# A change to a kernel

A Trainium2 kernel in Tile. Each change is traced through the code before it is run; then its result is given, and at the end why.

## The kernel

This version passes the check below.

~~~python
from collections import deque, namedtuple
from contextlib import ExitStack
import concourse.bass as bass
import concourse.tile as tile
from concourse import mybir
from concourse.bass import ts
from concourse.masks import make_identity
from concourse._compat import with_exitstack
FP = mybir.dt.float32
BF = mybir.dt.bfloat16
I32 = mybir.dt.int32
AF = mybir.ActivationFunctionType
ALU = mybir.AluOpType
AX = mybir.AxisListType
PSUM = bass.MemoryType.PSUM
P = 128
QB = 512
SUPPRESS = 20.0
EPS = 1e-5
Piece = namedtuple("Piece", "run cost shared", defaults=(True,))
def spans(total, step):
    return [(a, min(step, total - a)) for a in range(0, total, step)]
@with_exitstack
def tile_cross_attention_stack(ctx: ExitStack, tc: tile.TileContext, t: dict, out: bass.AP):
    nc = tc.nc
    x, cond = t["x"], t["ctx_2048"]
    _, S, C = x.shape
    _, T, CT = cond.shape
    NQ = S // P
    NC = C // P
    NCT = CT // P
    NB = S // QB
    QT = QB // P
    TCH = spans(T, P)
    NT = len(TCH)
    TBK = spans(T, 512)
    NK = len(TBK)
    TAIL, NTAIL = TBK[-1]
    masked_names = ["L0_xattn_", "L2_xattn_", "L3_xattn_"]
    NP = 22
    LAST_ADDED = 6
    const = ctx.enter_context(tc.tile_pool(name="const", bufs=1))
    weights = ctx.enter_context(tc.tile_pool(name="weights", bufs=2))
    heads = ctx.enter_context(tc.tile_pool(name="heads", bufs=2))
    probs = ctx.enter_context(tc.tile_pool(name="probs", bufs=NP))
    work = ctx.enter_context(tc.tile_pool(name="work", bufs=2))
    small = ctx.enter_context(tc.tile_pool(name="small", bufs=2))
    dram = ctx.enter_context(tc.tile_pool(name="dram", bufs=1, space=bass.MemoryType.DRAM))
    ps_o = ctx.enter_context(tc.tile_pool(name="ps_o", bufs=1, space=PSUM))
    ps_m = ctx.enter_context(tc.tile_pool(name="ps_m", bufs=1, space=PSUM))
    scores_pools = ctx.enter_context(ExitStack())
    ident = const.tile([P, P], FP, name="ident")
    make_identity(nc, ident)
    ones = const.tile([P, P], FP, name="ones")
    nc.vector.memset(ones, 1.0)
    class Scores:
        turn = 0
        def by_pairs(self):
            scores_pools.close()
            self.pairs = scores_pools.enter_context(tc.tile_pool(name="ps_s", bufs=2, space=PSUM))
            self.third = scores_pools.enter_context(tc.tile_pool(name="ps_b", bufs=1, space=PSUM))
            self.banks = None
        def singly(self):
            scores_pools.close()
            self.pairs = self.third = None
            self.banks = scores_pools.enter_context(tc.tile_pool(name="ps_t", bufs=6, space=PSUM))
        def pair(self, shape=(2, QB)):
            return self.pairs.tile([P, *shape], FP, name="s")
        def b(self):
            return self.third.tile([P, 2, QB], FP, name="b")
        def heads(self, three):
            if self.banks:
                return [self.banks.tile([P, 1, QB], FP, name="t") for _ in range(2)]
            self.turn += 1
            return [self.b() if three and self.turn % 3 == 0 else self.pair()]
    psum = Scores()
    psum.by_pairs()
    xs = const.tile([P, NB, NC, QB], FP, name="xs")
    xT_dram = [dram.tile([NB, P, NC, QB], FP, name=f"xT{l}") for l in range(4)]
    ctxT_dram = dram.tile([P, NCT, T], FP, name="ctxT")
    NL = len(masked_names)
    NTOK = 4 * NL
    def token_numbers():
        idx = const.tile([P, NTOK], I32, name="tok_idx")
        for l, name in enumerate(masked_names):
            for s, which, queue in ((0, "A", nc.sync), (2, "B", nc.scalar)):
                queue.dma_start(
                    out=idx[:, 4 * l + s : 4 * l + s + 2],
                    in_=t[name + "token_indices_" + which]
                    .rearrange("(o s) -> o s", o=1).to_broadcast((P, 2)),
                )
        tok = const.tile([P, NTOK], FP, name="tok")
        nc.vector.tensor_copy(tok, idx)
        wrap = small.tile([P, NTOK], FP, name="wrap", bufs=1)
        nc.vector.tensor_scalar(wrap, tok, 0.0, float(T), ALU.is_lt, ALU.mult)
        nc.vector.tensor_tensor(tok, tok, wrap, ALU.add)
        return tok
    def key_order(tok):
        N = NT + NTAIL
        pos = probs.tile([P, N], FP, name="p")
        nc.gpsimd.iota(
            pos[:, :NT], pattern=[[P, NT]], base=0, channel_multiplier=1,
            allow_small_or_imprecise_dtypes=True,
        )
        nc.gpsimd.iota(
            pos[:, NT:], pattern=[[1, NTAIL]], base=TAIL, channel_multiplier=0,
            allow_small_or_imprecise_dtypes=True,
        )
        square = [P, NTOK, NTOK]
        def across(v):
            return v.rearrange("p (j o) -> p j o", o=1).to_broadcast(square)
        def along(v):
            return v.rearrange("p (o i) -> p o i", o=1).to_broadcast(square)
        before = probs.tile(square, FP, name="p")
        nc.gpsimd.memset(before, 1.0)
        nc.gpsimd.affine_select(
            before, before, pattern=[[1, NTOK], [-1, NTOK]], compare_op=ALU.is_gt, fill=0.0,
            base=0, channel_multiplier=0,
        )
        pair = probs.tile(square, FP, name="p")
        first = const.tile([P, NTOK], FP, name="first")
        keep = small.tile([P, NTOK], FP, name="keep", bufs=1)
        nc.vector.tensor_tensor(pair, across(tok), along(tok), ALU.is_equal)
        nc.vector.tensor_tensor(pair, pair, before, ALU.mult)
        nc.vector.tensor_reduce(first, pair, AX.X, ALU.max)
        nc.vector.tensor_scalar(first, first, 0.0, None, ALU.is_equal)
        nc.vector.scalar_tensor_tensor(first, tok, 0.0, first, ALU.is_ge, ALU.mult)
        nc.vector.scalar_tensor_tensor(first, tok, float(T), first, ALU.is_lt, ALU.mult)
        rank = const.tile([P, NTOK], FP, name="rank")
        nc.vector.tensor_tensor(pair, along(tok), across(tok), ALU.is_lt)
        nc.vector.tensor_tensor(pair, pair, along(first), ALU.mult)
        nc.vector.tensor_reduce(rank, pair, AX.X, ALU.add)
        count = small.tile([P, 1], FP, name="count", bufs=1)
        nc.vector.tensor_reduce(count, first, AX.X, ALU.add)
        where = small.tile([P, NTOK], FP, name="where", bufs=1)
        nc.vector.tensor_tensor(where, tok, rank, ALU.subtract)
        nc.vector.tensor_tensor(where, where, first, ALU.mult)
        nc.vector.tensor_scalar(keep, first, -4.0 * T, 4.0 * T, ALU.mult, ALU.add)
        nc.vector.tensor_tensor(where, where, keep, ALU.add)
        mine = small.tile([P, NTOK], FP, name="mine", bufs=1)
        nc.vector.tensor_tensor(mine, tok, first, ALU.mult)
        src = const.tile([P, N], FP, name="src")
        def sources(a, b):
            n = b - a
            wide = [P, n, NTOK]
            def tokens_of(v):
                return v.rearrange("p (o j) -> p o j", o=1).to_broadcast(wide)
            def at_positions(v):
                return v.rearrange("p (n o) -> p n o", o=1).to_broadcast(wide)
            test = probs.tile(wide, FP, name="p")
            spec = probs.tile([P, n], FP, name="p")
            place = probs.tile([P, n], FP, name="p")
            to, at = src[:, a:b], pos[:, a:b]
            nc.vector.tensor_tensor(test, at_positions(at), tokens_of(where), ALU.is_ge)
            nc.vector.tensor_reduce(to, test, AX.X, ALU.add)
            nc.vector.tensor_tensor(to, to, at, ALU.add)
            nc.vector.tensor_scalar(place, at, count, float(T), ALU.add, ALU.subtract)
            nc.vector.scalar_tensor_tensor(to, place, 0.0, to, ALU.is_lt, ALU.mult)
            nc.vector.tensor_tensor(test, at_positions(place), tokens_of(rank), ALU.is_equal)
            nc.vector.tensor_tensor(test, test, tokens_of(mine), ALU.mult)
            nc.vector.tensor_reduce(spec, test, AX.X, ALU.add)
            nc.vector.tensor_tensor(to, to, spec, ALU.add)
        rows = const.tile([P, NT], I32, name="src_rows")
        sources(0, NT)
        nc.vector.tensor_copy(rows, src[:, :NT])
        return rows, src[:, NT:], lambda: sources(NT, N)
    def width(c):
        return sum(m for _, m in TCH[c : c + 2])
    def context_slice(c, held):
        a = TCH[c][0]
        n = width(c)
        ct = work.tile([P, NCT, 2 * P], FP, name="ct", bufs=3)
        nc.sync.dma_start(out=ct[:, :, :n], in_=ctxT_dram[:, :, a : a + n])
        held[c] = lambda k: ct[:, k, :n]
    def gather(c):
        rows = probs.tile([P, 2, CT], FP, name="p")
        for d, (_, m) in enumerate(TCH[c : c + 2]):
            nc.gpsimd.indirect_dma_start(
                out=rows[:m, d, :], out_offset=None, in_=cond[0],
                in_offset=bass.IndirectOffsetOnAxis(ap=src_rows[:m, c + d : c + d + 1], axis=0),
            )
        return rows
    def first_context_slice(c, rows):
        ct = work.tile([P, NCT, 2 * P], FP, name="ct", bufs=3)
        pt = psum.b().rearrange("p d (k j) -> p d k j", j=P)
        chunks = TCH[c : c + 2]
        for d, (_, m) in enumerate(chunks):
            for k in range(NCT):
                nc.tensor.transpose(pt[:, d, k, :m], rows[:m, d, ts(k, P)], ident[:m, :m])
        a, n, m = TCH[c][0], width(c), chunks[0][1]
        nc.scalar.copy(
            ct[:, :, :n].rearrange("p k (d j) -> p d k j", j=m), pt[:, : len(chunks), :, :m]
        )
        nc.sync.dma_start(out=ctxT_dram[:, :, a : a + n], in_=ct[:, :, :n])
        return lambda k: ct[:, k, :n]
    RA, RB, RE = 0, 3, 6
    HALVES = (0, 64)
    tail_keys = [const.tile([P, NTAIL], BF, name=f"tail_keys{l}") for l in range(NL)]
    bias_rows = const.tile([P, S], BF, name="bias_rows")
    def three_parts(src, shape, put):
        rest = src
        for i in range(2):
            part = small.tile([P, *shape], BF, name=f"part{i}")
            nc.vector.tensor_copy(part, rest)
            nc.vector.tensor_copy(put(i), part)
            less = small.tile([P, *shape], FP, name=f"less{i}")
            nc.vector.tensor_tensor(less, rest, part, ALU.subtract)
            rest = less
        nc.vector.tensor_copy(put(2), rest)
    def masks_parts():
        masks = probs.tile([P, 2, NQ], FP, name="p")
        with nc.allow_non_contiguous_dma(reason="2048 values of a mask, once"):
            nc.sync.dma_start(out=masks[:, 0, :], in_=t["mask_S_fk1"].rearrange("(n p) -> p n", p=P))
            nc.sync.dma_start(out=masks[:, 1, :], in_=t["mask_S_fk0"].rearrange("(n p) -> p n", p=P))
        parts = const.tile([P, 6, NQ], FP, name="mask_parts")
        def make():
            nc.vector.tensor_scalar(masks, masks, -1.0, 1.0, ALU.mult, ALU.add)
            nc.vector.tensor_scalar(masks, masks, -SUPPRESS, None, ALU.mult)
            for m in range(2):
                three_parts(masks[:, m, :], [NQ], lambda i: parts[:, 3 * m + i, :])
        return parts, make
    def bias_rows_of(b):
        bias_cols = probs.tile([P, QT, P], FP, name="p")
        nc.gpsimd.memset(bias_cols, 0.0)
        for h in HALVES:
            nc.gpsimd.tensor_copy(
                bias_cols[:, :, h + RA : h + RE],
                mask_parts[:, :, b * QT : (b + 1) * QT].rearrange("p r q -> p q r"),
            )
        def transposed():
            pt = ps_m.tile([P, QT, P], FP, name="pm")
            for q in range(QT):
                nc.tensor.transpose(pt[:, q, :], bias_cols[:, q, :], ident)
            nc.vector.tensor_copy(bias_rows[:, ts(b, QB)], pt.rearrange("p a b -> p (a b)"))
        return Piece(transposed, 0.5)
    row_of = const.tile([P, 2], FP, name="row_of")
    for j, (r0, r1) in enumerate(((RA, RB), (RB, RE))):
        for h in HALVES:
            nc.vector.tensor_reduce(
                row_of[h : h + 64, j : j + 1], ident[h : h + 64, h + r0 : h + r1], AX.X, ALU.add
            )
    def token_marks(l):
        marks = probs.tile([P, 2, NTAIL], FP, name="p")
        for to, j in ((0, 0), (1, 2)):
            nc.vector.tensor_scalar(
                marks[:, to, :], src_tail, tok[:, 4 * l + j : 4 * l + j + 1], None,
                ALU.is_equal,
            )
            nc.vector.scalar_tensor_tensor(
                marks[:, to, :], src_tail, tok[:, 4 * l + j + 1 : 4 * l + j + 2],
                marks[:, to, :], ALU.is_equal, ALU.max,
            )
        only = probs.tile([P, NTAIL], FP, name="p")
        nc.vector.tensor_tensor(only, marks[:, 0, :], marks[:, 1, :], ALU.is_gt)
        nc.vector.tensor_scalar(tail_keys[l], only, row_of[:, 0:1], None, ALU.mult)
        nc.vector.scalar_tensor_tensor(
            tail_keys[l], marks[:, 1, :], row_of[:, 1:2], tail_keys[l], ALU.mult, ALU.add
        )
    QUARTERS = (0, 32, 64, 96)
    bo_of = []
    normw = const.tile([P, NC], FP, name="normw")
    den_rows = const.tile([P, 4], FP, name="den_rows")
    one_row = const.tile([P, 1], FP, name="one_row")
    sel = const.tile([64, 4, 4, 32], FP, name="sel")
    def small_constants():
        with nc.allow_non_contiguous_dma(reason="columns of 256 values"):
            for name in masked_names:
                bo_of.append(const.tile([P, NC], FP, name="bo_" + name))
                nc.gpsimd.dma_start(out=bo_of[-1], in_=t[name + "bo"].rearrange("(k p) -> p k", p=P))
            nc.gpsimd.dma_start(out=normw, in_=t["L1_xattn_norm_w"].rearrange("(k p) -> p k", p=P))
        nc.gpsimd.memset(sel, 0.0)
        for h, r in enumerate(QUARTERS):
            nc.gpsimd.tensor_copy(den_rows[:, h : h + 1], ident[:, r + 16 : r + 17])
            nc.gpsimd.tensor_copy(
                sel[:, :, h, :16], ident[:64, :64].rearrange("p (g d) -> p g d", d=16)
            )
        nc.vector.tensor_reduce(one_row, den_rows, AX.X, ALU.add)
    factors = dram.tile([NB, P, QT], FP, name="factors")
    def two_values(v, wv, c, ct):
        f = wv.shape[2]
        chunks = TCH[c : c + 2]
        m = chunks[0][1]
        pv = ps_m.tile([P, QB // P, P], FP, name="pm")
        for d, (_, md) in enumerate(chunks):
            for k in range(NCT):
                nc.tensor.matmul(
                    pv[:md, d, :f], ct(k)[:, d * P : d * P + md], wv[:, k, :],
                    start=(k == 0), stop=(k == NCT - 1),
                )
        nc.scalar.copy(v[:m, c : c + len(chunks), :], pv[:m, : len(chunks), :f])
    class Block:
        pass
    class Masked:
        BLOCKS, HEADS = 8, 2
        SUBS = [(0, 1)]
        def __init__(self, l):
            self.l, self.name = l, masked_names[l]
        def load(self, n):
            u = Block()
            u.layer, u.n = self, n
            u.kT = u.v = None
            u.wq = weights.tile([P, NC, P], FP, name="wq")
            u.wk = weights.tile([P, NCT, P], FP, name="wk", bufs=1)
            u.wv = weights.tile([P, NCT, P], FP, name="wv", bufs=1)
            for to, w in ((u.wq, "Wq"), (u.wk, "Wk"), (u.wv, "Wv")):
                nc.sync.dma_start(
                    out=to,
                    in_=t[self.name + w][:, ts(n, P)].rearrange("(k p) f -> p k f", p=P),
                )
            return u
        def load_wo(self, u):
            u.wo = weights.tile([P, C], FP, name="wo")
            nc.sync.dma_start(out=u.wo, in_=t[self.name + "Wo"][ts(u.n, P), :])
        def projections(self, u):
            def keys(c, ct):
                if u.kT is None:
                    u.kT = heads.tile([P, T], FP, name="kT")
                a, n = TCH[c][0], width(c)
                pk = ps_m.tile([P, QB], FP, name="pm")[:, :n]
                for k in range(NCT):
                    nc.tensor.matmul(pk, u.wk[:, k, :], ct(k), start=(k == 0), stop=(k == NCT - 1))
                nc.scalar.copy(u.kT[:, a : a + n], pk)
            def values(c, ct):
                if u.v is None:
                    u.v = heads.tile([P, NT, P], FP, name="v")
                two_values(u.v, u.wv, c, ct)
            return keys, values
        def own_keys(self, u):
            return []
        def own_values(self, u):
            return []
        def query_pieces(self, unit):
            xt = unit.transposed_x()
            def queries():
                unit.q = heads.tile([P, QB], FP, name="q", bufs=3)
                pq = ps_m.tile([P, QB], FP, name="pm")
                for k in range(NC):
                    nc.tensor.matmul(
                        pq, unit.u.wq[:, k, :], xt[:, k, :], start=(k == 0), stop=(k == NC - 1)
                    )
                nc.scalar.mul(unit.q, pq, 64 ** -0.5)
            return [(11, Piece(queries, 2.0))]
    class Grouped:
        BLOCKS = 4
        SUBS = [(0, 1, 2, 3)]
        name = "L1_xattn_"
        ks = vs = None
        def load(self, n):
            u = Block()
            u.layer, u.n = self, n
            u.kT = u.v = None
            if n == 0:
                self.wk = weights.tile([P, NCT, 64], FP, name="wk", bufs=1)
                self.wv = weights.tile([P, NCT, 64], FP, name="wv", bufs=1)
                for to, w in ((self.wk, "wk"), (self.wv, "wv")):
                    nc.sync.dma_start(
                        out=to, in_=t[self.name + w].rearrange("(k p) f -> p k f", p=P)
                    )
            u.wq = weights.tile([P, NC, 4, 32], FP, name="wq")
            nc.gpsimd.memset(u.wq, 0.0)
            with nc.allow_non_contiguous_dma(reason="16 columns of a head at a time"):
                for k in range(NC):
                    nc.sync.dma_start(
                        out=u.wq[:, k, :, :16],
                        in_=t[self.name + "wq"][ts(k, P), ts(n, 64)].rearrange(
                            "p (h d) -> p h d", d=16
                        ),
                    )
            for k in range(NC):
                nc.gpsimd.tensor_scalar(
                    u.wq[:, k], u.wq[:, k], normw[:, k : k + 1], None, ALU.mult
                )
            return u
        def load_wo(self, u):
            u.wo = weights.tile([P, C], FP, name="wo")
            nc.gpsimd.memset(u.wo, 0.0)
            for h, r in enumerate(QUARTERS):
                nc.sync.dma_start(
                    out=u.wo[r : r + 16, :],
                    in_=t[self.name + "wo"][64 * u.n + 16 * h : 64 * u.n + 16 * h + 16, :],
                )
        def projections(self, u):
            if u.n:
                return None
            def keys(c, ct):
                if self.ks is None:
                    self.ks = heads.tile([64, T], FP, name="ks", bufs=1)
                a, n = TCH[c][0], width(c)
                pk = ps_m.tile([P, QB], FP, name="pm")[:64, :n]
                for k in range(NCT):
                    nc.tensor.matmul(
                        pk, self.wk[:, k, :], ct(k), start=(k == 0), stop=(k == NCT - 1)
                    )
                nc.scalar.copy(self.ks[:, a : a + n], pk)
            def values(c, ct):
                if self.vs is None:
                    self.vs = heads.tile([P, NT, 64], FP, name="vs", bufs=1)
                two_values(self.vs, self.wv, c, ct)
            return keys, values
        def own_keys(self, u):
            def spread(a, n):
                if u.kT is None:
                    u.kT = heads.tile([P, T], FP, name="kT")
                pk = ps_m.tile([P, QB], FP, name="pm")[:, :n]
                nc.tensor.matmul(
                    pk, sel[:, u.n].rearrange("p h d -> p (h d)"), self.ks[:, a : a + n],
                    start=True, stop=True,
                )
                nc.scalar.activation(u.kT[:, a : a + n], pk, AF.Identity, bias=one_row)
            return [Piece(lambda a=a, n=n: spread(a, n), n / 512) for a, n in TBK]
        def own_values(self, u):
            def spread():
                u.v = heads.tile([P, NT, 32], FP, name="v")
                nc.gpsimd.memset(u.v, 0.0)
                nc.gpsimd.memset(u.v[:, :, 16:17], 1.0)
                for c0, n, m in ((0, NT - 1, P), (NT - 1, 1, TCH[-1][1])):
                    nc.gpsimd.tensor_copy(
                        u.v[:m, c0 : c0 + n, :16], self.vs[:m, c0 : c0 + n, ts(u.n, 16)]
                    )
            return [Piece(spread, 0.0)]
        def query_pieces(self, unit):
            xt = unit.transposed_x()
            factor = work.tile([P, QB], FP, name="factor")
            src = factors[unit.b].rearrange("p q -> (p q)").rearrange("(o n) -> o n", o=1)
            nc.sync.dma_start(out=factor, in_=src.to_broadcast((P, QB)))
            def queries():
                unit.q = heads.tile([P, QB], FP, name="q", bufs=3)
                pq = ps_m.tile([P, QB], FP, name="pm")
                for k in range(NC):
                    nc.tensor.matmul(
                        pq, unit.u.wq[:, k].rearrange("p h d -> p (h d)"), xt[:, k, :],
                        start=(k == 0), stop=(k == NC - 1),
                    )
                nc.vector.tensor_tensor(unit.q, pq, factor, ALU.mult)
            return [(7, Piece(queries, 2.0))]
    layers = [Masked(0), Grouped(), Masked(1), Masked(2)]
    def first_x(b):
        pt = psum.pair()
        for k in range(NC):
            for q in range(QT):
                nc.tensor.transpose(pt[:, k, ts(q, P)], x_rows[b][:, q, ts(k, P)], ident)
        nc.scalar.copy(xs[:, b], pt)
    def keep(l, b):
        nc.sync.dma_start(out=xT_dram[l][b], in_=xs[:, b])
    def norm_factors(l, b):
        held = {}
        def squares():
            held["x"] = work.tile([P, NC, QB], FP, name="xT")
            nc.scalar.activation(held["x"], xs[:, b], AF.Square)
        def rms():
            pt = ps_m.tile([P, QT], FP, name="pm")
            for q in range(QT):
                for k in range(NC):
                    nc.tensor.matmul(
                        pt[:, q : q + 1], held["x"][:, k, columns(q)], ones[:, :1],
                        start=(k == 0), stop=(k == NC - 1),
                    )
            by = small.tile([P, QT], FP, name="rms")
            nc.vector.tensor_scalar(by, pt, 16.0 / C, 16.0 * EPS, ALU.mult, ALU.add)
            nc.scalar.activation(by, by, AF.Sqrt)
            nc.vector.reciprocal(by, by)
            with nc.allow_non_contiguous_dma(reason="512 values, four at a time"):
                nc.sync.dma_start(out=factors[b], in_=by)
        return [
            (11, Piece(lambda: keep(l, b), 0.0)), (11, Piece(squares, 0.0)),
            (12, Piece(rms, 1.5)),
        ]
    def rows_of_x(b):
        pt = psum.pair((QT, C))
        for q in range(QT):
            for k in range(NC):
                nc.tensor.transpose(pt[:, q, ts(k, P)], xs[:, b, k, ts(q, P)], ident)
        x_rows_of[b] = work.tile([P, QT, C], FP, name="ct", bufs=3)
        nc.scalar.copy(x_rows_of[b], pt)
    x_rows_of = {}
    def rows_out(b, rows, q, n):
        nc.sync.dma_start(
            out=out[0, b * QB + q * P : b * QB + (q + n) * P, :].rearrange(
                "(n p) c -> p n c", p=P
            ),
            in_=rows[:, q : q + n, :],
        )
    def columns(q):
        return slice(q, QB, QT)
    def on_all_partitions(cols, to):
        n = cols.shape[1]
        rows = dram.tile([4, P, QT], FP, name="cols", bufs=4)[:n]
        with nc.allow_non_contiguous_dma(reason="1024 values, four at a time"):
            nc.sync.dma_start(out=rows.rearrange("h p q -> p h q"), in_=cols)
        for tile_, heads_ in to:
            src = rows[heads_].rearrange("(o h) p q -> o (h p q)", o=1)
            nc.sync.dma_start(out=tile_, in_=src.to_broadcast(tile_.shape))
    class Unit:
        def __init__(self, l, u, b, sub):
            self.l, self.u, self.b, self.sub = l, u, b, sub
            self.layer = u.layer
            self.pair = self.layer.SUBS[sub]
            self.masked = isinstance(self.layer, Masked)
            self.p = [None] * NT
            self.final = self.l == len(layers) - 1 and u.n == self.layer.BLOCKS - 1
            self.very_last = self.final and b == NB - 1
            self.added = LAST_ADDED if self.very_last else NT
        def rows(self, h):
            size = P // len(self.pair)
            return slice(size * h, size * h + size)
        def transposed_x(self):
            if self.masked and self.u.n == 0:
                return xs[:, self.b]
            xt = work.tile([P, NC, QB], FP, name="xT")
            nc.sync.dma_start(out=xt, in_=xT_dram[self.l][self.b])
            return xt
        def masked_scores(self, c):
            a, m = TCH[c]
            s = psum.pair()
            for h in range(2):
                r = self.rows(h)
                nc.tensor.matmul(
                    s[:m, h, :], self.u.kT[r, a : a + m], self.q[r, :],
                    start=True, stop=(a != TAIL),
                )
            if a == TAIL:
                for h in range(2):
                    r = self.rows(h)
                    nc.tensor.matmul(
                        s[:m, h, :], tail_keys[self.layer.l][r, :], bias_rows[r, ts(self.b, QB)],
                        start=False, stop=True,
                    )
            p = self.p[c] = probs.tile([P, 2, QB], FP, name="p")
            nc.scalar.copy(p[:m], s[:m])
            if c == 1:
                self.top = work.tile([P, 2, QB], FP, name="top", bufs=1)
                nc.vector.tensor_tensor(self.top, s, self.p[0], ALU.max)
            elif c:
                nc.vector.tensor_tensor(self.top[:m], s[:m], self.top[:m], ALU.max)
        def row_maxima(self, i, h, s):
            full = QT * (NK - 1)
            r = self.rows(h)
            if i < full:
                q, k = divmod(i, NK - 1)
                todo = [(q, *TBK[k], 0)]
            else:
                todo = [(q, TAIL, NTAIL, q * NTAIL) for q in range(QT)]
            for q, a, n, at in todo:
                nc.tensor.matmul(
                    s[:, at : at + n], self.q[r, columns(q)], self.u.kT[r, a : a + n],
                    start=True, stop=True,
                )
                yield
        def row_maximum(self, i, h, s):
            if i == 0 and h == 2:
                self.top = small.tile([P, 4, QT, NK], FP, name="row_top")
            of = slice(h, h + s.shape[1])
            q, k = divmod(i, NK - 1)
            if q < QT:
                nc.vector.tensor_reduce(self.top[:, of, q, k : k + 1], s, AX.X, ALU.max)
            else:
                nc.vector.tensor_reduce(
                    self.top[:, of, :, NK - 1],
                    s[:, :, : QT * NTAIL].rearrange("p h (q k) -> p h q k", k=NTAIL),
                    AX.X, ALU.max,
                )
        def maxima(self):
            ntop = small.tile([P, len(self.pair), QT], FP, name="ntop")
            if self.masked:
                pt = psum.pair((2, QT, P))
                for h in range(2):
                    for q in range(QT):
                        nc.tensor.transpose(pt[:, h, q, :], self.top[:, h, columns(q)], ident)
                nc.vector.tensor_reduce(ntop, pt, AX.X, ALU.max, negate=True)
                self.spread = work.tile([P, 2, QB], FP, name="spread", bufs=1)
                on_all_partitions(
                    ntop, [(self.spread.rearrange("n h q -> n (h q)"), slice(0, 2))]
                )
            else:
                nc.vector.tensor_reduce(ntop, self.top, AX.X, ALU.max, negate=True)
                on_all_partitions(
                    ntop,
                    [(self.q[r + 16 : r + 17, :], slice(h, h + 1)) for h, r in enumerate(QUARTERS)],
                )
        def maxima_spread(self):
            self.less = psum.b()
            nc.scalar.copy(self.less, self.spread)
        def subtract(self, c):
            m = TCH[c][1]
            nc.vector.tensor_tensor(self.p[c][:m], self.p[c][:m], self.less[:m], ALU.add)
        def masked_exp(self, c):
            m = TCH[c][1]
            p = self.p[c]
            nc.scalar.activation(p[:m], p[:m], AF.Exp)
            if c == 0:
                self.sums = work.tile([P, 2, QB], FP, name="sums")
                nc.gpsimd.tensor_copy(self.sums, p)
            elif c < self.added:
                nc.gpsimd.tensor_tensor(self.sums[:m], self.sums[:m], p[:m], ALU.add)
        def scores_again(self, c, h, s):
            a, m = TCH[c]
            r = self.rows(h)
            nc.tensor.matmul(
                s[:m], self.u.kT[r, a : a + m], self.q[r, :], start=True, stop=True
            )
            yield
        def grouped_exp(self, c, h, s):
            m = TCH[c][1]
            if h % 2 == 0:
                p = probs.tile([P, 2, QB], FP, name="p")
                self.p[c] = (self.p[c] or ()) + (p,)
            of = slice(h % 2, h % 2 + s.shape[1])
            nc.scalar.activation(self.p[c][h // 2][:m, of, :], s[:m], AF.Exp)
        def values(self, c, part=None):
            u = self.u
            _, m = TCH[c]
            if c == 0 and not part:
                self.po = ps_o.tile([P, QB], FP, name="po")
            for h in range(len(self.pair)):
                r = self.rows(h)
                if self.masked:
                    to, v, p = self.po[r, :], u.v[:m, c, r], self.p[c][:m, h, :]
                else:
                    at = ts(part, QB // 2)
                    to, v = self.po[r, at], u.v[:m, c, :]
                    p = self.p[c][h // 2][:m, h % 2, at]
                nc.tensor.matmul(
                    to, v, p, start=(c == 0 and not part), stop=(c == NT - 1 and part != 0)
                )
            if self.masked and self.very_last:
                if c == 0:
                    self.dens = ps_m.tile([P, QB], FP, name="pm")
                todo = [self.p[c]] if c >= self.added else []
                if c == NT - 1:
                    todo.append(self.sums)
                for p in todo:
                    k = m if p is self.p[c] else P
                    for h in range(2):
                        nc.tensor.matmul(
                            self.dens[self.rows(h), :], ones[:k, :64], p[:k, h, :],
                            start=(c == self.added), stop=(p is self.sums),
                        )
            if c == NT - 1 and part != 0:
                if self.masked and self.very_last:
                    self.oT = work.tile([P, 2, QB], FP, name="spread", bufs=1)[:, 0, :]
                else:
                    self.oT = work.tile([P, QB], FP, name="oT", bufs=1)
                nc.scalar.copy(self.oT, self.po)
        @property
        def last(self):
            return self.sub == len(self.layer.SUBS) - 1
        def denominators(self):
            rden = small.tile([P, len(self.pair), QT], FP, name="rden")
            if self.masked:
                h = 0
                for pt in psum.heads(False):
                    of = range(h, h + pt.shape[1])
                    pt = pt.rearrange("p h (q k) -> p h q k", k=P)
                    for h in of:
                        for q in range(QT):
                            nc.tensor.transpose(
                                pt[:, h - of[0], q, :], self.sums[:, h, columns(q)], ident
                            )
                    h += 1
                    nc.vector.tensor_reduce(rden[:, of[0] : h, :], pt, AX.X, ALU.add)
                nc.vector.reciprocal(rden, rden)
            else:
                pd = ps_m.tile([P, QT, 4], FP, name="pm")
                for q in range(QT):
                    nc.tensor.matmul(
                        pd[:, q, :], self.oT[:, columns(q)], den_rows, start=True, stop=True
                    )
                nc.vector.reciprocal(rden, pd.rearrange("p q h -> p h q"))
            self.by = work.tile([P, QB], FP, name="by", bufs=1)
            on_all_partitions(
                rden,
                [(self.by[self.rows(h)], slice(h, h + 1)) for h in range(len(self.pair))],
            )
        def divide(self):
            nc.gpsimd.tensor_tensor(self.oT, self.oT, self.by, ALU.mult)
        def project(self):
            k = 0
            for py in psum.heads(False):
                of = range(k, k + py.shape[1])
                for k in of:
                    nc.tensor.matmul(
                        py[:, k - of[0], :], self.u.wo[:, ts(k, P)], self.oT, start=True, stop=True
                    )
                k += 1
                if self.masked and self.u.n == self.layer.BLOCKS - 1 - (self.l == len(layers) - 1):
                    for j in of:
                        bo, to = bo_of[self.layer.l][:, j : j + 1], xs[:, self.b, j, :]
                        nc.vector.scalar_tensor_tensor(
                            to, py[:, j - of[0], :], bo, to, ALU.add, ALU.add
                        )
                else:
                    to = xs[:, self.b, of[0] : k, :]
                    nc.vector.tensor_tensor(to, py, to, ALU.add)
        def project_rows(self, py=None):
            py = py or psum.pair((QT, C))
            for q in range(QT):
                nc.tensor.matmul(
                    py[:, q, :], self.oT[:, ts(q, P)], self.u.wo, start=True, stop=True
                )
            rows = x_rows_of[self.b]
            nc.vector.tensor_tensor(rows, py, rows, ALU.add)
            for q in (0, QT // 2):
                rows_out(self.b, rows, q, QT // 2)
        def x_below(self):
            pairs = [psum.pair(), psum.pair()]
            self.py = [pairs[q // 2][:, q % 2, :C] for q in range(QT)]
            for q in range(QT):
                for k in range(NC):
                    nc.tensor.matmul(
                        self.py[q][:, ts(k, P)], xs[:, self.b, k, ts(q, P)], ident,
                        start=(k == 0), stop=False,
                    )
        def quarters(self, before):
            rden = work.tile([P, NC, QB], FP, name="xT")[:, 0, :]
            for q in range(QT):
                nc.vector.reciprocal(rden[:, ts(q, P)], self.dens[:, ts(q, P)])
                nc.gpsimd.tensor_tensor(
                    self.oT[:, ts(q, P)], self.oT[:, ts(q, P)], rden[:, ts(q, P)], ALU.mult
                )
            before.project_rows(psum.b().rearrange("p a (b c) -> p (a b) c", c=C))
            rows = work.tile([P, QT, C], FP, name="ct", bufs=3)
            for q in range(QT):
                nc.tensor.matmul(
                    self.py[q], self.oT[:, ts(q, P)], self.u.wo, start=False, stop=True,
                )
                nc.scalar.copy(rows[:, q, :], self.py[q])
                rows_out(self.b, rows, q, 1)
        def finish(self):
            if self.very_last:
                return [(0, Piece(lambda: self.quarters(of[len(units) - 2]), 2.0))]
            if self.final:
                found = [
                    (2, Piece(self.denominators, 1.0, False)), (5, Piece(self.divide, 0.0)),
                ]
                if self.b < NB - 2:
                    found.append((10 - 2 * self.b, Piece(self.project_rows, 2.0, False)))
                return found
            last = 10 if self.masked else 8
            return [
                (2 if self.masked else 3, Piece(self.denominators, 1.0, not self.masked)),
                (5, Piece(self.divide, 0.0)), (last, Piece(self.project, 2.0, False)),
            ]
    blocks = [(l, n) for l, layer in enumerate(layers) for n in range(layer.BLOCKS)]
    tok = token_numbers()
    made = {(0, 0): layers[0].load(0)}
    x_rows = [probs.tile([P, QT, C], FP, name="p") for _ in range(NB)]
    for b in range(NB):
        nc.scalar.dma_start(
            out=x_rows[b], in_=x[0, ts(b, QB), :].rearrange("(n p) c -> p n c", p=P)
        )
    mask_parts, make_mask_parts = masks_parts()
    src_rows, src_tail, tail_sources = key_order(tok)
    context_rows = deque(gather(c) for c in range(0, NT, 2))
    units = []
    for i, (l, n) in enumerate(blocks):
        for b in range(NB):
            for sub in range(len(layers[l].SUBS)):
                units.append((i, b, sub))
    of = {}
    def unit_of(k):
        if k not in of:
            i, b, sub = units[k]
            of[k] = Unit(blocks[i][0], made[blocks[i]], b, sub)
        return of[k]
    for b in range(NB):
        first_x(b)
        if b == 0:
            for _, piece in layers[0].query_pieces(unit_of(0)):
                piece.run()
    tail_sources()
    make_mask_parts()
    biases = [bias_rows_of(b) for b in range(NB)]
    first_keys, first_values = layers[0].projections(made[0, 0])
    slices = {}
    def first_context(i):
        c = 2 * i
        if c < NT:
            slices[c] = first_context_slice(c, context_rows.popleft())
    def first_block(i):
        if 2 * i + 2 < NT:
            first_keys(2 * i + 2, slices[2 * i + 2])
        first_context(i + 2)
        if 0 <= 2 * i < NT:
            first_values(2 * i, slices[2 * i])
    first_context(0)
    first_block(-1)
    def first_unit(i):
        if i < NT / 2:
            first_block(i)
        if i == 1:
            layers[0].load_wo(made[0, 0])
            for b in range(NB):
                keep(0, b)
                pieces.at(2 * i + 2 + 2 * b, [(0, biases[b])])
        if i == 3:
            token_marks(0)
        if i == 7:
            small_constants()
            for l in range(1, NL):
                token_marks(l)
            start_block(0)
    class Pieces:
        def __init__(self):
            self.fill, self.later = deque(), deque()
            self.due = {}
            self.credit = 0.0
        def at(self, step, found):
            for steps, piece in found:
                self.due.setdefault(step + steps, []).append(piece)
        def own(self, steps):
            cost, taken = 0.0, False
            for step in steps:
                for piece in self.due.pop(step, ()):
                    piece.run()
                    cost += piece.cost
                    taken |= piece.shared and piece.cost > 0
            return cost, taken
        def pair(self, steps, pairs):
            cost, taken = self.own(steps)
            many = len(self.fill) + len(self.later) > pairs
            while self.fill and not taken and (many or not cost):
                piece = self.fill.popleft()
                piece.run()
                cost += piece.cost
                taken = piece.shared and piece.cost > 0
        def steps(self, steps, share):
            self.credit = max(min(self.credit + share, 2.5), -2.5)
            cost, taken = self.own(steps)
            self.credit -= cost
            while self.fill and not taken and self.credit >= self.fill[0].cost / 2:
                piece = self.fill.popleft()
                piece.run()
                self.credit -= piece.cost
                taken = piece.shared and piece.cost > 0
        def release(self):
            self.fill.extend(self.later)
            self.later.clear()
        def flush(self):
            self.release()
            while self.fill:
                self.fill.popleft().run()
        def left(self):
            return sum(piece.cost for queue in (self.fill, self.later) for piece in queue)
    pieces = Pieces()
    def start_block(i):
        if i + 1 == len(blocks):
            start = units.index((i, 0, 0)) * NT
            for b, at in enumerate((2, 12, 38, NB * NT + 9)):
                piece = Piece(lambda b=b: rows_of_x(b), 1.0, False)
                if b == NB - 1:
                    piece = Piece(lambda: of[len(units) - 1].x_below(), 2.0, False)
                pieces.at(start + at, [(0, piece)])
            return
        l, n = blocks[i + 1]
        layer = layers[l]
        nxt = made[l, n] = layer.load(n)
        loads, held = deque(), {}
        def chunks(make, cost):
            def piece(c):
                make(c, held[c])
                if loads:
                    loads.popleft()()
            loads.extend(lambda c=c: context_slice(c, held) for c in range(0, NT, 2))
            return [Piece(lambda c=c: piece(c), cost(c)) for c in range(0, NT, 2)]
        makers = layer.projections(nxt)
        first, second = [], []
        if makers:
            first = chunks(makers[0], lambda c: width(c) / P)
            second = chunks(makers[1], lambda c: float(len(TCH[c : c + 2])))
            for _ in range(3):
                loads.popleft()()
        first += layer.own_keys(nxt)
        second += layer.own_values(nxt)
        grouped = i and not isinstance(layers[blocks[i - 1][0]], Masked)
        (pieces.later if grouped else pieces.fill).extend(first)
        (pieces.later if i else pieces.fill).extend(second)
    def after(k):
        i, b, _ = units[k]
        l, n = blocks[i]
        if n + 1 < layers[l].BLOCKS or not of[k].last:
            return []
        if l + 1 == len(layers):
            return []
        if isinstance(layers[l + 1], Masked):
            return [(11, Piece(lambda: keep(l + 1, b), 0.0))]
        return norm_factors(l + 1, b)
    DELAY, LAG = 5, 2
    N = len(units) * NT
    class Step:
        def __init__(self, step):
            self.step = step
            self.ka, self.ca = divmod(step, NT)
            kb, self.cb = divmod(step - NT - DELAY, NT)
            self.kv, self.cv = divmod(step - NT - DELAY - LAG, NT)
            self.scoring = unit_of(self.ka) if self.ka < len(units) else None
            self.exping = of[kb] if 0 <= kb < len(units) else None
            self.valuing = of[self.kv] if 0 <= self.kv < len(units) else None
        def begin(self):
            if not self.scoring or self.ca:
                return
            i, b, sub = units[self.ka]
            place = b * len(self.scoring.layer.SUBS) + sub
            if place == 0:
                pieces.flush()
                if i:
                    start_block(i)
            if place == 2 and i + 1 < len(blocks):
                layers[blocks[i + 1][0]].load_wo(made[blocks[i + 1]])
        def end(self):
            if self.scoring and self.ca == 7 and self.ka + 1 < len(units):
                ahead = unit_of(self.ka + 1)
                pieces.at(self.step - self.ca, ahead.layer.query_pieces(ahead))
            if self.valuing and self.cv == NT - 1:
                k = self.kv
                pieces.at(self.step, self.valuing.finish() + after(k))
                if units[k + 1 : k + 2] and units[k + 1][0] != units[k][0]:
                    pieces.release()
        def units_left(self):
            per_block = NB * len(self.scoring.layer.SUBS)
            _, b, sub = units[self.ka]
            return per_block - (b * len(self.scoring.layer.SUBS) + sub) - self.ca / NT
        def share(self):
            if self.scoring:
                left = self.units_left()
                return (pieces.left() + 5.0 * left) / (NT * left)
            return 0.0
        def grouped(self, three):
            def bank(tiles, j):
                return tiles[j][:, 0, :] if len(tiles) == 2 else tiles[0][:, j, :]
            scoring = self.scoring if self.scoring and not self.scoring.masked else None
            exping = self.exping if self.exping and not self.exping.masked else None
            valuing = self.valuing if self.valuing and not self.valuing.masked else None
            for part in range(2):
                tops = psum.heads(three) if scoring else []
                exps = psum.heads(three) if exping else []
                of_tops, of_exps = 2 * (1 - part), 2 * part
                going = []
                for j in range(2):
                    if tops:
                        going.append(scoring.row_maxima(self.ca, of_tops + j, bank(tops, j)))
                    if exps:
                        going.append(exping.scores_again(self.cb, of_exps + j, bank(exps, j)))
                while going:
                    going = [of_head for of_head in going if next(of_head, going) is None]
                for j, tile_ in enumerate(tops):
                    scoring.row_maximum(self.ca, of_tops + j, tile_)
                for j, tile_ in enumerate(exps):
                    exping.grouped_exp(self.cb, of_exps + j, tile_)
                if valuing:
                    valuing.values(self.cv, part)
    def masked(unit):
        return unit and unit.masked
    for first in range(0, N + NT + DELAY + LAG + 16, 2):
        pair = [Step(first), Step(first + 1)]
        if any(masked(x.scoring) for x in pair):
            if psum.banks:
                psum.by_pairs()
        elif pair[0].exping and not pair[0].exping.masked and not psum.banks:
            psum.singly()
        kn, cn = divmod(first + 2 - NT - DELAY, NT)
        ahead = of[kn] if cn == 0 and 0 <= kn < len(units) and of[kn].masked else None
        three = not ahead and not any(masked(x.exping) for x in pair)
        for x in pair:
            x.begin()
        for x in pair:
            if masked(x.exping):
                if x.cb == 0 and x is pair[1]:
                    x.exping.maxima_spread()
                x.exping.subtract(x.cb)
        for x in pair:
            if masked(x.scoring):
                x.scoring.masked_scores(x.ca)
        ends = all(masked(x.valuing) for x in pair) and pair[0].cv == NT - 1
        if ends:
            pair[0].valuing.values(NT - 1)
        for x in pair:
            if masked(x.exping):
                x.exping.masked_exp(x.cb)
        if ahead:
            ahead.maxima_spread()
        if not ends:
            for x in pair:
                if masked(x.valuing):
                    x.valuing.values(x.cv)
        first_unit(first // 2)
        together = masked(pair[0].scoring) and (masked(pair[1].exping) or not pair[1].exping)
        for x in pair:
            x.grouped(three)
            x.end()
            if not together:
                pieces.steps([x.step], x.share())
        if together:
            pieces.pair([first, first + 1], round(pair[0].units_left() * NT / 2))
        if ends:
            pair[1].valuing.values(0)
        for x in pair:
            if x.scoring and x.ca == NT - 1:
                x.scoring.maxima()
    last = {}
    order = mybir.DependencyInfo(mybir.DependencyClass.NoSync, mybir.DependencyReason.DATA)
    for ins in nc.cur_bb.bb.instructions:
        if ins.engine in (nc.tensor.engine, nc.scalar.engine, nc.vector.engine):
            if ins.engine in last:
                tc.add_manual_dep(ins, last[ins.engine].name, order, reason="written order")
            last[ins.engine] = ins
_PARTS = {
    "L0_xattn_": ["Wq", "Wk", "Wv", "Wo", "bo", "token_indices_A", "token_indices_B"],
    "L1_xattn_": ["wq", "wk", "wv", "wo", "norm_w"],
    "L2_xattn_": ["Wq", "Wk", "Wv", "Wo", "bo", "token_indices_A", "token_indices_B"],
    "L3_xattn_": ["Wq", "Wk", "Wv", "Wo", "bo", "token_indices_A", "token_indices_B"],
}
_INS = ["x", "ctx_2048", "mask_S_fk1", "mask_S_fk0"] + [p + n for p, ns in _PARTS.items() for n in ns]
def kernel(**inputs):
    import numpy as _np
    import concourse.bacc as _bacc
    import concourse.tile as _tile
    from concourse import mybir as _mybir
    from concourse.bass_utils import run_bass_kernel_spmd as _run
    nc = _bacc.Bacc("TRN2", target_bir_lowering=False, num_devices=1)
    arrays, aps = {}, {}
    for name in _INS:
        a = _np.ascontiguousarray(inputs[name])
        arrays[f"in_{name}_dram"] = a
        aps[name] = nc.dram_tensor(
            f"in_{name}_dram", a.shape, _mybir.dt.from_np(a.dtype), kind="ExternalInput"
        ).ap()
    shape = arrays["in_x_dram"].shape
    out = nc.dram_tensor("out_0_dram", shape, _mybir.dt.float32, kind="ExternalOutput").ap()
    with _tile.TileContext(nc) as tc:
        tile_cross_attention_stack(tc, aps, out)
    r = _run(nc, [arrays], core_ids=[0])
    return r.results[0]["out_0_dram"]
~~~

## The check

Each version is built for the chip and then run in the instruction-level simulator with its race detector on. The run must end, and the outputs must be finite and agree with the reference within bounds. A version can fail by a data race, a semaphore race, a deadlock, NaN or inf, wrong values, a read of memory that it has not written, or a refusal by the build. The simulator fills memory that was never written with NaN and refuses most reads of bytes that still belong to an earlier tile. Tile gives a tile its slot at its first write; tiles of one tag take their slots in the order in which the code first writes them, while other ready work may be reordered; a deadlock over slots is found when the kernel is built. The race detector takes semaphore waits and drains, with what follows from them, as order. Queue order serves between TensorE's matmuls and transposes, except in the row-tile case below; on another engine it does not order a compute instruction's write after an earlier compute instruction's read, whatever the distance. It also counts as data races, when nothing orders them, two engines on one PSUM bank and 32-partition quadrant, reads included; two matmuls from different row tiles of one tiling mode into one bank and quadrant; and two Pool instructions in which different Q7 cores both read or both write the same 16 partitions, the cores being counted from each operand's start partition. A wait on an engine's compute instruction covers its earlier compute instructions. Most reads of SBUF or PSUM bytes last written under another tensor's name are refused, padding included.

## Change 1, to the kernel above

~~~diff
--- before.py
+++ after.py
@@ -81,16 +81,19 @@
     NL = len(masked_names)
     NTOK = 4 * NL
     def token_numbers():
-        idx = const.tile([P, NTOK], I32, name="tok_idx")
+        idx = small.tile([1, NTOK], I32, name="tok_idx", bufs=1)
         for l, name in enumerate(masked_names):
             for s, which, queue in ((0, "A", nc.sync), (2, "B", nc.scalar)):
                 queue.dma_start(
                     out=idx[:, 4 * l + s : 4 * l + s + 2],
-                    in_=t[name + "token_indices_" + which]
-                    .rearrange("(o s) -> o s", o=1).to_broadcast((P, 2)),
-                )
+                    in_=t[name + "token_indices_" + which].rearrange("(o s) -> o s", o=1),
+                )
+        row = small.tile([1, NTOK], FP, name="tok_row", bufs=1)
+        nc.vector.tensor_copy(row, idx)
+        pt = ps_m.tile([P, NTOK], FP, name="pm")
+        nc.tensor.matmul(pt, ones[:1, :], row, start=True, stop=True)
         tok = const.tile([P, NTOK], FP, name="tok")
-        nc.vector.tensor_copy(tok, idx)
+        nc.vector.tensor_copy(tok, pt)
         wrap = small.tile([P, NTOK], FP, name="wrap", bufs=1)
         nc.vector.tensor_scalar(wrap, tok, 0.0, float(T), ALU.is_lt, ALU.mult)
         nc.vector.tensor_tensor(tok, tok, wrap, ALU.add)
@@ -208,13 +211,19 @@
             rest = less
         nc.vector.tensor_copy(put(2), rest)
     def masks_parts():
-        masks = probs.tile([P, 2, NQ], FP, name="p")
-        with nc.allow_non_contiguous_dma(reason="2048 values of a mask, once"):
-            nc.sync.dma_start(out=masks[:, 0, :], in_=t["mask_S_fk1"].rearrange("(n p) -> p n", p=P))
-            nc.sync.dma_start(out=masks[:, 1, :], in_=t["mask_S_fk0"].rearrange("(n p) -> p n", p=P))
+        rows = small.tile([2 * NQ, P], FP, name="mask_rows", bufs=1)
+        for m, name in enumerate(("mask_S_fk1", "mask_S_fk0")):
+            nc.sync.dma_start(
+                out=rows[m * NQ : (m + 1) * NQ, :], in_=t[name].rearrange("(n p) -> n p", p=P)
+            )
         parts = const.tile([P, 6, NQ], FP, name="mask_parts")
         def make():
-            nc.vector.tensor_scalar(masks, masks, -1.0, 1.0, ALU.mult, ALU.add)
+            pt = ps_m.tile([P, 2, NQ], FP, name="pm")
+            nc.tensor.transpose(
+                pt.rearrange("p m n -> p (m n)"), rows, ident[: 2 * NQ, : 2 * NQ]
+            )
+            masks = probs.tile([P, 2, NQ], FP, name="p")
+            nc.vector.tensor_scalar(masks, pt, -1.0, 1.0, ALU.mult, ALU.add)
             nc.vector.tensor_scalar(masks, masks, -SUPPRESS, None, ALU.mult)
             for m in range(2):
                 three_parts(masks[:, m, :], [NQ], lambda i: parts[:, 3 * m + i, :])
@@ -266,7 +275,9 @@
         with nc.allow_non_contiguous_dma(reason="columns of 256 values"):
             for name in masked_names:
                 bo_of.append(const.tile([P, NC], FP, name="bo_" + name))
+                nc.vector.memset(bo_of[-1], 0.0)
                 nc.gpsimd.dma_start(out=bo_of[-1], in_=t[name + "bo"].rearrange("(k p) -> p k", p=P))
+            nc.vector.memset(normw, 0.0)
             nc.gpsimd.dma_start(out=normw, in_=t["L1_xattn_norm_w"].rearrange("(k p) -> p k", p=P))
         nc.gpsimd.memset(sel, 0.0)
         for h, r in enumerate(QUARTERS):
@@ -730,7 +741,8 @@
                 return [(0, Piece(lambda: self.quarters(of[len(units) - 2]), 2.0))]
             if self.final:
                 found = [
-                    (2, Piece(self.denominators, 1.0, False)), (5, Piece(self.divide, 0.0)),
+                    (4 if self.b == NB - 2 else 2, Piece(self.denominators, 1.0, False)),
+                    (7, Piece(self.divide, 0.0)),
                 ]
                 if self.b < NB - 2:
                     found.append((10 - 2 * self.b, Piece(self.project_rows, 2.0, False)))
~~~

### Trace

**Step 1. Inventory, in diff order.**
- `token_numbers`: `tok_idx` shrinks to [1, 12] in `small`. New `tok_row` [1, 12]. A new one-row matmul writes a `pm` tile in `ps_m`, which is copied to `tok`.
- `masks_parts`: new `mask_rows` [2*NQ, P] in `small`, filled by two DMAs. `make` transposes it into a `pm` tile. The `probs` tile `masks` moves into `make`.
- `small_constants`: vector memsets of `bo_of[-1]` and `normw` before their DMAs.
- `finish`, final block: `denominators` moves from +2 to +4 for b == NB-2, and `divide` moves from +5 to +7 for every b.

**Step 2. Sizes.** `enumerate((2, 12, 38, NB * NT + 9))` gives four batches, so NB = 4, S = 2048, NQ = 16. `row_maxima` needs 4*(NK-1)+1 steps per unit, so NT is of the form 4m+1. Query pieces come at 11, before the next unit, so NT > 11. A probability tile lives for NT+7 steps and `NP` is 22, so NT = 13 fits and 17 would not. C = 256 and NCT = 4 follow from the shapes and piece costs. The exact T is not printed.

**Step 3. Token matmul.** `ones[:1, :]` is [1, 128] and `row` is [1, 12], so the product is [128, 12] with K = 1. Both operands start at partition 0 in SBUF, and the fp32 output is 48 bytes of one bank. `ones` is memset before the call, and `row` is written by `nc.vector.tensor_copy(row, idx)` after six DMAs that cover all 12 columns. Is a broadcast through the PE the same value? Each output is 1.0 times one index, with nothing else summed. `start=True` clears old written-bits. VectorE reads `pt` as its only PSUM input. This closes.

**Step 4. Mask transpose.** DMAs fill partitions 0..15 and 16..31 of `rows`. The transpose gives pt[p, m*16+n] = rows[m*16+n, p] = mask_m[n*128+p], which is the old layout. `ident[:32, :32]` matches the 32 input partitions. The output [128, 32] fp32 takes 128 bytes. The name `masks` is local to `make` and is written from `pt` before the second `tensor_scalar`. Values and legality hold.

**Step 5. Slots in the start-up.** `masks` was the fifth `probs` tile. Now it follows 4 `x_rows`, `pos`, `before`, `pair`, 3 tiles of `sources(0, NT)`, 7 gathers and 3 tiles of `tail_sources`: 20 tiles, so it is number 21 of 22. The four `bias_cols` follow, by which time the `x_rows` have been read by `first_x`, and `before` and `pair` are dead. No cycle arises here. The single `pm` slot passes from the token tile (read at once) to the queries tile (read by `nc.scalar.mul`) to the mask tile (read at once).

**Step 6. Space.** Bytes per partition, padded to 32, with T = 1536+t:
- Old const is 24480 plus src and tail keys.
- weights 8192; heads 41216+12t.
- probs 90112; work 45056; small 1504.

That is 210560 plus about 22t+52. The change adds 512+64. Against 208 KiB = 212992 this fits up to t of about 80 before padding. The Trainium skill's SBUF page gives the usable size only as approximately 208 KiB, and T is not printed, so a refusal cannot be established.

**Step 7. Memsets.** Each memset covers the whole tile that its DMA then overwrites. Tile tracks write-after-write and orders the two. Readers come after the DMA. Harmless.

**Step 8. `divide` at +7.** `project_rows` is due at 10-2b: 10 for b=0 and 8 for b=1. Both follow 7. For b=2 `project_rows` runs inside `quarters`, 13 steps later. The single `by` slot is next written at least 13 steps on. The single `oT` slot is not taken by the very last unit, which uses `spread`. Order is kept.

**Step 9. `denominators` at +4 for b=2: when?** Values of unit k run at `step - NT - DELAY - LAG`, so the last of unit k is at k*NT + NT-1 + NT+7. For k = len(units)-2 and N = len(units)*NT, that is N+6. The piece was due at N+8 and is now due at N+10. Is `sums` still alive? It has two slots, and only b=3 takes the other, so the data is safe.

**Step 10. What holds the PSUM pairs at N+10?** `start_block` of the last block sets start = N-4*NT, and its fourth entry is at start + NB*NT + 9 = N+9. There `x_below` runs `pairs = [psum.pair(), psum.pair()]`. Pool `ps_s` has `bufs=2`, so both "s" slots are taken. The first matmuls write both. The tiles stay live until `quarters`, which issues `nc.tensor.matmul(self.py[q], ..., start=False, stop=True)` and `nc.scalar.copy(rows[:, q, :], self.py[q])`. `quarters` is placed at offset 0 of the last unit's end, N+NT+6 = N+19.

At N+10 `denominators` calls `psum.heads(False)`. The mode is by pairs, since the last block is masked and `singly` needs a non-masked `exping`. `three` is False, so it returns `self.pair()`, a third "s" tile while two are held. Before the change the order was denominators at N+8, then x_below at N+9: the denominators tile was read by its `tensor_reduce` and released.

**Step 11. Can the scheduler escape?** Could the transposes of `denominators` be delayed until after `quarters`? The first writes of "s" tiles keep code order, but the third still needs a release from the first two. That release needs the last `self.py` matmuls and copies. The closing loop chains TensorE instructions in written order, and those matmuls are written after the transposes.

Data closes the cycle independently: `before.project_rows` inside `quarters` reads b=2's `oT`, divided by `by`, which comes from these transposes. On TensorE it is also written before the `self.py` matmuls. So transposes wait for a slot, the slot waits for the matmuls, and the matmuls are ordered after the transposes. The step numbers N+9 and N+10 do not depend on NT.

**Step 12. Other batches.** For b=0 and b=1 `denominators` stays at +2, far before N+9. The very last unit takes its sums from `self.dens` in `ps_m`, not a pair. Only b=2 crosses `x_below`.

**Step 13. Weighing.** The token, mask and memset hunks close. Space is tight but unproven as a fault. The certain fault on every schedule is the third "s" tile requested while `x_below` holds both slots. The forecast is a deadlock over slots, expected when the kernel is built.

Verdict before the run: it deadlocks (chance of passing: 4 in 100).

### Result

The version deadlocked.

~~~text
DeadlockException: Deadlock detected!
Tile s_30777 (needed by I-30778, InstMatmult from kernel.py::667) is waiting for a slot of tag 's' (without tag= or offset=, a tile's tag is its name) of pool 'ps_s' (bufs=2); all of that tag's slots are held by s_30757, s_30758.
If the tiles on a line above must be live at the same time, raise bufs= for their tag or give some of them another tag.
  line 1041, in kernel: with _tile.TileContext(nc) as tc:
~~~

## Trying a fix

Steps 9 to 11 of the trace found this fault. The slots held by s_30757 and s_30758 fit the two pairs of `x_below` at N+9, and s_30777 with its I-30778 fits the first transpose of `denominators` for b=2, moved to N+10. A repair can put the short-lived tile first; moving `x_below` keeps the +4.

~~~diff
--- before.py
+++ after.py
@@ -858,5 +858,5 @@
         if i + 1 == len(blocks):
             start = units.index((i, 0, 0)) * NT
-            for b, at in enumerate((2, 12, 38, NB * NT + 9)):
+            for b, at in enumerate((2, 12, 38, NB * NT + 11)):
                 piece = Piece(lambda b=b: rows_of_x(b), 1.0, False)
                 if b == NB - 1:
~~~

The transposes at N+10 now take one s tile, which `tensor_reduce` releases before `x_below` claims both slots at N+11. Nothing else asks for a pair until `quarters` at N+19, whose `project_rows` uses `psum.b()`. The divide at N+13 still precedes `quarters`. No tile or bank is added. What remains is a fault in the start-up hunks that the deadlock hid, which seems unlikely. Chance of passing: 90 in 100.

The patched version passed the check.

The run confirms that the patched version builds and passes, though it was not run on a chip. The patch cures the fault: the b=2 pair is released before `x_below` takes both slots. It gives up the early start of `x_below`, two steps later, and keeps all of change 1. Restoring +2 for `denominators` is another place to mend, untried. The start-up hunks passed only together with the rest.

## Why change 1 failed

The deciding rule is that tiles of one tag get their slots at their first writes, in code order, and a tag has `bufs` slots. A request written after enough long-held tiles to fill the tag can be served only if some holder's release does not depend on that request's instruction or on anything ordered after it. The rule comes from the check's statement, and the message shows it applied.

The `x_below` lines also stand in the original kernel. There `denominators` at N+8 was written first, and its `tensor_reduce` freed the tile.

On a chip. The build stops while the instructions are being ordered, so no program exists and nothing reaches a chip.

The trace in hindsight. The trace's forecast was right, but one sentence of step 11 is false: data does not close the cycle independently. The `self.py` matmuls read nothing that comes from the b=2 `oT` or `by`, so only the written-order chain puts them after `before.project_rows` and the transposes. Step 1's "for every b" is also too wide: for b=3 `finish` returns before the `divide` entry, so only b=0 to 2 move. Step 10 decided the case, and step 11's written-order chain on TensorE closed the cycle. Recounting confirms NB = 4, the end of values at N+6, `quarters` at N+19, `masks` as `probs` tile 21 of 22, and 210560 plus about 22t+52 bytes before the change. Step 6 left space open because T is not printed. The patched version keeps the same added buffers, so its build settles that doubt. It also keeps the token, mask, memset and `divide` changes of steps 3, 4, 7 and 8, and the +4 of step 9, which the check therefore accepts together.

To carry over. When a scheduled piece is delayed, compute its absolute step and that of every piece that holds slots of the same tag across steps. Here a place one step after `x_below` put a third request behind two tiles whose release was ordered after it.
